# A change to a kernel

A Trainium2 kernel in Tile for eight cores. Each change is traced through the code before it is run; then its result is given, and at the end why.

## The inputs

The reference program's inputs, by name, type and shape, before any split over the cores:

~~~text
x: bfloat16 [2, 128, 256, 256]
L0_conv_W_qkv: bfloat16 [384, 128]
L0_conv_W_out: bfloat16 [128, 128]
L0_conv_rel_height: bfloat16 [23, 32]
L0_conv_rel_width: bfloat16 [23, 32]
L1_conv_w1: bfloat16 [128, 128, 5, 1]
L1_conv_w3: bfloat16 [128, 1, 3, 1]
L1_conv_w4: bfloat16 [128, 3, 1, 8]
~~~

## The kernel

This version passes the check below.

~~~python
import numpy as np
from concourse import mybir, bass
from concourse.libnrt import ArmIdentity, get_dma_mask_from_physical
from concourse.kernels.custom_comms.mesh import tile_mesh_allgather_device
AF = mybir.ActivationFunctionType
OP = mybir.AluOpType
BF = mybir.dt.bfloat16
F32 = mybir.dt.float32
GRP = [list(range(8))]
LOG = {ArmIdentity(k, n=128).logical: ArmIdentity(k, n=128) for k in range(128)}
SCALE = 32 ** -0.5
NEG = -1e30
LIM = 2.0 ** 40
EPS = 1e-5
CORD = [(4, 2), (6, 4), (10, 4), (14, 4), (18, 4), (22, 4), (26, 4), (30, 4), (34, 4), (38, 4), (42, 4), (46, 4), (50, 4), (54, 4), (0, 4), (58, 4), (62, 2)]
NCH = len(CORD)
CW = 1024
def sub8(m):
    bits = [i for i in range(16) if m >> i & 1]
    if len(bits) > 8:
        bits = bits[::2]
    return sum(1 << i for i in bits[:8])
def input_shard_spec():
    return {}
def constants():
    fl = np.zeros((8, 128, 12), np.float32)
    for c in range(8):
        s = c % 4
        fl[c, :, 0] = s > 0
        fl[c, :, 1] = s < 3
        fl[c, :, 2] = s == 0
        fl[c, :, 3] = s == 3
        fl[c, :, 4:] = [(1 / 16 if k // 4 == c // 4 else 0.0) for k in range(8)]
    e = np.zeros((128, 4, 64), np.float32)
    bias = np.zeros((128, 2), np.float32)
    for h in range(4):
        for a in range(6):
            for b in range(10):
                e[32 * h + a, h, a * 10 + b] = 1
                e[32 * h + 6 + b, h, a * 10 + b] = 1
        e[32 * h + 16, h, 60:] = 1
        bias[32 * h + 16] = NEG
        bias[32 * h + 12:32 * h + 16, 0] = NEG
        bias[32 * h + 6:32 * h + 10, 1] = NEG
    blk = np.kron(np.eye(32), np.ones((4, 4))).astype(np.float32)
    return fl, e, bias, blk, np.eye(128, dtype=np.float32)
def kernel(tc, ins, outs):
    nc = tc.nc
    pid = nc.partition_id()
    x, out = ins["x"], outs[0]
    fl_d, e_d, bias_d, blk_d, id_d = [nc.inline_tensor(a, name=n) for a, n in zip(constants(), ("c_fl", "c_e", "c_bias", "c_blk", "c_id"))]
    drecv = nc.dram_tensor("drecv", [7, 8, 128, CW], BF)
    with tc.sbuf_pool(name="pers", bufs=1) as pers:
        xn = pers.tile([128, 68, 256], BF, name="xn")
        ident = pers.tile([128, 128], BF, name="ident")
        blk = pers.tile([128, 128], F32, name="blk")
        flags = pers.tile([128, 12], F32, name="flags")
        eps = pers.tile([128, 1], F32, name="eps")
        WcT = pers.tile([128, 7, 128], BF, name="WcT")
        CcT = pers.tile([128, 4, 128], BF, name="CcT")
        W4 = pers.tile([128, 3, 128], BF, name="W4")
        halo = pers.tile([128, 2, 768], BF, name="halo")
        st2 = pers.tile([128, 33, 6], F32, name="st2")
        nc.scalar.preload_act_table_set("natural_log_exp_and_others")
        nc.vector.memset(eps[:], EPS)
        nc.gpsimd.dma_start(out=flags[:], in_=fl_d[bass.ds(pid, 1), :, :].rearrange("a p f -> (a p) f"))
        nc.gpsimd.dma_start(out=blk[:], in_=blk_d[:, :])
        nc.gpsimd.dma_start(out=ident[:], in_=id_d[:, :])
        def group_stats(pool, psum, sb, tag):
            every = pool.tile([128, 8, 2], F32, name=f"every{tag}")
            tile_mesh_allgather_device(tc, every[:], sb[:], "R p f -> S p R f", replica_groups=GRP)
            w = pool.tile([128, 2, 8], F32, name=f"w{tag}")
            nc.vector.tensor_tensor(out=w[:], in0=every[:].rearrange("p r f -> p f r"),
                                    in1=flags[:, 4:12].unsqueeze(1).to_broadcast([128, 2, 8]), op=OP.mult)
            m2 = pool.tile([128, 2], F32, name=f"m2{tag}")
            nc.vector.tensor_reduce(out=m2[:], in_=w[:], axis=mybir.AxisListType.X, op=OP.add)
            nc.tensor.matmul(psum, lhsT=blk[:], rhs=m2[:], start=True, stop=True)
            mr = pool.tile([128, 2], F32, name=f"mr{tag}")
            ms = pool.tile([128, 2], F32, name=f"ms{tag}")
            nc.vector.tensor_copy(mr[:], psum)
            nc.vector.tensor_tensor(out=ms[:, 0:1], in0=mr[:, 0:1], in1=mr[:, 0:1], op=OP.mult)
            nc.vector.tensor_tensor(out=ms[:, 1:2], in0=mr[:, 1:2], in1=ms[:, 0:1], op=OP.subtract)
            nc.vector.tensor_scalar(out=ms[:, 1:2], in0=ms[:, 1:2], scalar1=0.0, scalar2=None, op0=OP.max)
            nc.scalar.activation(out=ms[:, 0:1], in_=ms[:, 1:2], func=AF.Ln, bias=eps[:], scale=1.0)
            nc.scalar.activation(out=mr[:, 1:2], in_=ms[:, 0:1], func=AF.Exp, scale=-0.5)
            return mr
        with tc.sbuf_pool(name="p1", bufs=1) as p1, tc.sbuf_pool(name="p1b", bufs=2) as p1b:
            b, s = pid // 4, pid % 4
            def rows(at, n):
                return x[bass.ds(b, 1), :, bass.ds(at, n), :].rearrange("b c h w -> c (b h) w")
            for i in range(8):
                nc.sync.dma_start(out=xn[:, 2 + 8 * i:10 + 8 * i], in_=rows(s * 64 + 8 * i, 8))
            nc.sync.dma_start(out=xn[:, 0:2], in_=rows((s * 64 + 254) % 256, 2))
            nc.sync.dma_start(out=xn[:, 66:68], in_=rows((s * 64 + 64) % 256, 2))
            Wqk = p1.tile([32, 4, 128], BF, name="Wqk")
            RT = p1.tile([32, 18], BF, name="RT")
            Wn = p1.tile([128, 4, 128], BF, name="Wn")
            w3n = p1.tile([128, 3], BF, name="w3n")
            w4n = p1.tile([128, 3, 8], BF, name="w4n")
            Eh = p1.tile([128, 4, 64], BF, name="Eh")
            bias = p1.tile([128, 2], F32, name="bias")
            wq = ins["L0_conv_W_qkv"]
            nc.scalar.dma_start(out=Wqk[:], in_=wq[0:128, :].rearrange("(h d) c -> d h c", h=4))
            nc.scalar.dma_start(out=Wn[:, 0:3], in_=wq[:, :].rearrange("(k o) c -> o k c", k=3))
            nc.scalar.dma_start(out=Wn[:, 3], in_=ins["L0_conv_W_out"][:, :])
            with nc.allow_non_contiguous_dma(reason="tiny table"):
                nc.scalar.dma_start(out=RT[:, 0:9], in_=ins["L0_conv_rel_height"][5:22:2, :].rearrange("r d -> d r"))
                nc.scalar.dma_start(out=RT[:, 9:18], in_=ins["L0_conv_rel_width"][5:22:2, :].rearrange("r d -> d r"))
            nc.gpsimd.dma_start(out=Eh[:], in_=e_d[:, :, :])
            nc.gpsimd.dma_start(out=bias[:], in_=bias_d[:, :])
            Tt = p1.tile([128, 4, 18], BF, name="Tt")
            LF = p1.tile([128, 2, 4, 4, 4, 32], BF, name="LF")
            WT = p1.tile([128, 4, 128], BF, name="WT")
            WoT = WT[:, 3]
            WvT = WT[:, 2]
            ones = p1.tile([128, 32], BF, name="ones")
            lnb = p1.tile([128, 1], F32, name="lnb")
            acc = p1.tile([128, 96], F32, name="acc")
            ok = p1.tile([128, 96], F32, name="ok")
            okm = p1.tile([128, 1], F32, name="okm")
            one1 = p1.tile([128, 1], F32, name="one1")
            bad = p1.tile([1, 1], mybir.dt.int32, name="bad")
            ones64 = p1.tile([128, 64], BF, name="ones64")
            nc.gpsimd.memset(one1[:], 1.0)
            nc.gpsimd.memset(ones64[:], 1.0)
            nc.gpsimd.memset(halo[:], 0.0)
            w1n = p1.tile([128, 128, 5], BF, name="w1n")
            w3f = p1.tile([128, 3], F32, name="w3f")
            w3g = p1.tile([128, 3], F32, name="w3g")
            w1k = p1.tile([128, 5, 128], BF, name="w1k")
            tap = p1.tile([128, 5, 128], BF, name="tap")
            Wcn = p1.tile([128, 7, 128], F32, name="Wcn")
            Wcb = p1.tile([128, 4, 128], BF, name="Wcb")
            Ccn = p1.tile([128, 4, 128], BF, name="Ccn")
            zt = [p1.tile([128, 12, 260], BF, name=f"zt{i}") for i in range(2)]
            zus = [p1.tile([128, 4, 16, 64], BF, name=f"zu{i}") for i in range(2)]
            kzs = [p1.tile([128, 4, 16, 64], BF, name=f"kz{i}") for i in range(2)]
            qbs = [p1.tile([128, 4, 2, 512], BF, name=f"qb{i}") for i in range(2)]
            zsave = p1.tile([128, 2, 256], BF, name="zsave")
            knat = p1.tile([128, 68, 260], BF, name="knat")
            nc.vector.memset(lnb[:], 2.0 ** -62)
            nc.vector.memset(ones[:], 1.0)
            nc.vector.memset(LF[:], 0.0)
            nc.gpsimd.memset(qbs[0][:], 0.0)
            nc.gpsimd.memset(qbs[1][:], 0.0)
            for z in zt + [knat]:
                nc.gpsimd.memset(z[:, :, 0:2], 0.0)
                nc.gpsimd.memset(z[:, :, 258:260], 0.0)
            for z in zus + kzs:
                nc.gpsimd.memset(z[:, :, :, 60:64], 0.0)
            with tc.psum_pool(name="pw", bufs=2) as pw, tc.sbuf_pool(name="prep", bufs=1) as prep:
                nc.scalar.dma_start(out=w1n[:], in_=ins["L1_conv_w1"].rearrange("o i k u -> o i (k u)"))
                nc.scalar.dma_start(out=w3n[:], in_=ins["L1_conv_w3"].rearrange("o i s u -> o (i s u)"))
                nc.scalar.dma_start(out=w4n[:], in_=ins["L1_conv_w4"].rearrange("c k u g -> c k (u g)"))
                share = [3, 3, 3, 2, 3, 3, 3, 2]
                NB = sum(share)
                st1 = prep.tile([128, NB, 6], F32, name="st1")
                sa = prep.tile([128, 8, 2], F32, name="sa")
                junk = prep.tile([128, 4, 256], BF, name="junk")
                k = 0
                for i, m in enumerate(share):
                    r0 = 2 + 8 * i
                    for u in range(m):
                        nc.vector.bn_stats(out=st1[:, k], in_=xn[:, r0 + 2 * u:r0 + 2 * u + 2].rearrange("p a b -> p (a b)"))
                        k += 1
                    nc.scalar.activation(out=junk[:, 0:8 - 2 * m], in_=xn[:, r0 + 2 * m:r0 + 8], func=AF.Copy, accum_out=sa[:, i, 0:1])
                    nc.scalar.activation(out=junk[:, 0:8 - 2 * m], in_=xn[:, r0 + 2 * m:r0 + 8], func=AF.Square, accum_out=sa[:, i, 1:2])
                ag = prep.tile([128, 2], F32, name="ag")
                sb = prep.tile([128, 2], F32, name="sb")
                s2 = prep.tile([128, 2], F32, name="s2")
                nc.vector.bn_aggr(out=ag[:], in_=st1[:])
                nc.vector.tensor_tensor(out=sb[:, 0:1], in0=ag[:, 0:1], in1=ag[:, 0:1], op=OP.mult)
                nc.vector.tensor_tensor(out=ag[:, 1:2], in0=ag[:, 1:2], in1=sb[:, 0:1], op=OP.add)
                nc.vector.tensor_reduce(out=s2[:], in_=sa[:].rearrange("p j f -> p f j"), axis=mybir.AxisListType.X, op=OP.add)
                nc.vector.tensor_scalar(out=s2[:], in0=s2[:], scalar1=1 / 16384, scalar2=None, op0=OP.mult)
                nc.vector.scalar_tensor_tensor(out=sb[:], in0=ag[:], scalar=NB / 32, in1=s2[:], op0=OP.mult, op1=OP.add)
                pst = pw.tile([128, 2], F32, name="pst")
                mr = group_stats(p1, pst[:], sb, "a")
                pt = pw.tile([128, 4, 128], F32, name="pt")
                for j in range(4):
                    nc.tensor.matmul(pt[:, j], lhsT=Wn[:, j], rhs=ident[:], start=True, stop=True, skip_group_check=True)
                nc.vector.tensor_scalar(out=WT[:, 0], in0=pt[:, 0], scalar1=SCALE, scalar2=None, op0=OP.mult)
                nc.vector.tensor_copy(WT[:, 1:4], pt[:, 1:4])
                pr = pw.tile([128, 4, 18], F32, name="pr")
                for h in range(4):
                    nc.tensor.matmul(pr[:, h], lhsT=Wqk[:, h], rhs=RT[:], start=True, stop=True, skip_group_check=True)
                nc.vector.tensor_scalar(out=Tt[:], in0=pr[:], scalar1=SCALE, scalar2=None, op0=OP.mult)
                for w in range(2):
                    for a in range(4):
                        nc.vector.tensor_copy(LF[:, w, a, :, :, 0:6], Tt[:, :, 3 - a:9 - a].unsqueeze(1).to_broadcast([128, 4, 4, 6]))
                        nc.vector.tensor_copy(LF[:, w, :, a, :, 6 + 4 * w:12 + 4 * w],
                                              Tt[:, :, 12 - a:18 - a].unsqueeze(1).to_broadcast([128, 4, 4, 6]))
            with tc.psum_pool(name="pj", bufs=3) as pj, tc.psum_pool(name="psS", bufs=3) as psS, tc.psum_pool(name="psO", bufs=1) as psO, \
                    tc.sbuf_pool(name="p3", bufs=3) as p3:
                order = [0, 7, 1, 2, 3, 4, 5, 6]
                krow0 = {0: 0, 7: 0, 1: 4, 2: 4, 3: 4, 4: 4, 5: 4, 6: 4}
                krow1 = {6: 8}
                Fs = {}
                Qs = {}
                def patch(t, base, st):
                    py, px = divmod(st, 2)
                    a = t[:, base + py, px:px + 1]
                    return bass.AP(a.tensor, a.offset, [a.ap[0], [16, 16], [520, 6], [2, 10]])
                def prep_steps(n):
                    wi = order[n]
                    z, zu, kz = zt[n % 2], zus[n % 2], kzs[n % 2]
                    def mkz():
                        lo, hi = (0 if n < 2 else 2), (10 if wi == 6 else 12)
                        if n >= 2:
                            nc.vector.tensor_copy(z[:, 0:2, 2:258], zt[n % 2 if n == 2 else 1 - n % 2][:, 8:10, 2:258])
                        if wi == 6:
                            nc.vector.tensor_copy(z[:, 10:12, 2:258], zsave[:])
                        nc.vector.tensor_scalar(out=z[:, lo:hi, 2:258], in0=xn[:, 8 * wi + lo:8 * wi + hi], scalar1=mr[:, 0:1], scalar2=mr[:, 1:2],
                                                op0=OP.subtract, op1=OP.mult)
                        if wi == 7:
                            nc.vector.tensor_copy(zsave[:], z[:, 2:4, 2:258])
                        if wi == 0:
                            nc.vector.tensor_scalar(out=z[:, 0:2, 2:258], in0=z[:, 0:2, 2:258], scalar1=flags[:, 0:1], scalar2=None, op0=OP.mult)
                        if wi == 7:
                            nc.vector.tensor_scalar(out=z[:, 10:12, 2:258], in0=z[:, 10:12, 2:258], scalar1=flags[:, 1:2], scalar2=None, op0=OP.mult)
                    def mkk(i):
                        pk = pj.tile([128, 512], F32, name="pp")
                        nc.tensor.matmul(pk[:], lhsT=WT[:, 1], rhs=z[:, i:i + 2, 2:258], start=True, stop=True)
                        dst, srcp = knat[:, 8 * wi + i:8 * wi + i + 2, 2:258], pk[:].rearrange("p (a b) -> p a b", a=2)
                        if i % 4:
                            nc.scalar.copy(dst, srcp)
                        else:
                            nc.vector.tensor_copy(dst, srcp)
                    def mkq(st):
                        py, px = divmod(st, 2)
                        if st % 2 == 0:
                            Qs[n, st // 2] = p1b.tile([128, 2, 512], BF, name="qs")
                        qs = Qs[n, st // 2]
                        a = z[:, 2 + py, 2 + px:3 + px]
                        src = bass.AP(a.tensor, a.offset, [a.ap[0], [16, 16], [520, 4], [2, 8]])
                        pq = pj.tile([128, 512], F32, name="pp")
                        nc.tensor.matmul(pq[:], lhsT=WT[:, 0], rhs=src, start=True, stop=True)
                        nc.scalar.copy(qs[:, st % 2], pq[:])
                        if st % 2:
                            for h in range(4):
                                nc.sync.dma_start(out=qbs[st // 2][32 * h:32 * h + 32, h], in_=qs[32 * h:32 * h + 32])
                    def mkf(w, xh):
                        if w == 0 and xh == 0:
                            Fs[n] = p1b.tile([128, 4, 16, 4, 2, 4], BF, name="F")
                        Ff = Fs[n][:].rearrange("p s a x w y -> p (s a) x w y")
                        pf = pj.tile([128, 2, 4, 64], F32, name="pp")
                        for xx in range(2):
                            for yy in range(4):
                                xq = 2 * xh + xx
                                a = z[:, 2 + 2 * xq, 2 + 8 * w + 2 * yy:3 + 8 * w + 2 * yy]
                                src = bass.AP(a.tensor, a.offset, [a.ap[0], [260, 2], [1, 2], [16, 16]])
                                nc.tensor.matmul(pf[:, xx, yy], lhsT=LF[:, w, xq, yy].rearrange("p h f -> p (h f)"),
                                                 rhs=src, start=True, stop=True, skip_group_check=True)
                        nc.scalar.activation(out=Ff[:, :, 2 * xh:2 * xh + 2, w, :].rearrange("p a x y -> p x y a"), in_=pf[:], func=AF.Identity, bias=bias[:, w:w + 1])
                    def mkzu(st):
                        nc.gpsimd.tensor_copy(zu[:, st, :, 0:60].rearrange("p a (r c) -> p a r c", r=6), patch(z, 0, st))
                    def mkkz(st):
                        nc.gpsimd.tensor_copy(kz[:, st, :, 0:60].rearrange("p a (r c) -> p a r c", r=6), patch(knat, 8 * wi, st))
                    ks = [lambda i=i: mkk(i) for i in range(krow0[wi], krow1.get(wi, 12), 2)]
                    early = ks[:2]
                    ks = ks[2:]
                    slots = [ks + [lambda: mkzu(0), lambda: mkzu(1), lambda: mkzu(2), lambda: mkzu(3), lambda: mkkz(0)],
                             [lambda: mkq(0), lambda: mkq(1), lambda: mkf(0, 0), lambda: mkkz(1), lambda: mkkz(2), lambda: mkkz(3)],
                             [lambda: mkf(0, 1), lambda: mkf(1, 0), lambda: mkf(1, 1)],
                             []]
                    late = [lambda: mkq(2), lambda: mkq(3)]
                    return mkz, slots, late, early
                def scores(m, true_max=False):
                    n, st = divmod(m, 4)
                    kz, Qb, F = kzs[n % 2], qbs[st // 2], Fs[n]
                    P = p1b.tile([128, 8, 4, 32], BF, name="P")
                    for g in range(2):
                        S = psS.tile([128, 4, 4, 32], F32, name="S")
                        for h in range(4):
                            for half in range(2):
                                pr0 = 8 * half + 4 * g
                                nc.tensor.matmul(S[64 * half:64 * half + 64, :, h], lhsT=Eh[:, h],
                                                 rhs=F[:, st, pr0:pr0 + 4].rearrange("p a x w y -> p a (x w y)"),
                                                 start=(h == 0), stop=False, skip_group_check=True)
                        for j in range(4):
                            for half in range(2):
                                pr0 = 8 * half + 4 * g + j
                                nc.tensor.matmul(S[64 * half:64 * half + 64, j], lhsT=kz[:, st, pr0],
                                                 rhs=Qb[:, :, st % 2, 32 * pr0:32 * pr0 + 32], start=False,
                                                 stop=(j == 3 and not true_max), skip_group_check=True)
                        if true_max:
                            for half in range(2):
                                R = pj.tile([128, 4, 64], F32, name="pp")
                                for j in range(4):
                                    pr0 = 8 * half + 4 * g + j
                                    nc.tensor.matmul(R[:, j], lhsT=qpair(Qb, st, pr0), rhs=kz[:, st, pr0], start=(j == 0), stop=False, skip_group_check=True)
                                    for h in range(4):
                                        nc.tensor.matmul(R[32 * h:32 * h + 32, j], lhsT=F[:, st, pr0].rearrange("p x w y -> p (x w y)"),
                                                         rhs=Eh[:, h], start=False, stop=(j == 3), skip_group_check=True)
                                mx = p1b.tile([128, 4], F32, name="mx")
                                nc.vector.tensor_reduce(out=mx[:], in_=R[:], axis=mybir.AxisListType.X, op=OP.max)
                                for j in range(4):
                                    dg = p1b.tile([128, 128], BF, name="dg")
                                    nc.vector.tensor_scalar(out=dg[:], in0=ident[:], scalar1=mx[:, j:j + 1], scalar2=-1.0, op0=OP.mult, op1=OP.mult)
                                    nc.tensor.matmul(S[64 * half:64 * half + 64, j].rearrange("p h q -> p (h q)"), lhsT=ones64[:], rhs=dg[:],
                                                     start=False, stop=(j == 3), skip_group_check=True)
                        nc.scalar.activation(out=P[:, 4 * g:4 * g + 4], in_=S[:], func=AF.Exp, accum_out=acc[:, 3 * m + g:3 * m + g + 1])
                    return P
                def qpair(Qb, st, pr0):
                    t = p1b.tile([128, 4, 32], BF, name="qpair")
                    nc.vector.tensor_copy(t[:], Qb[:, :, st % 2, 32 * pr0:32 * pr0 + 32])
                    return t[:].rearrange("p h q -> p (h q)")
                def values(m, g, V):
                    n, st = divmod(m, 4)
                    zu = zus[n % 2]
                    pV = pj.tile([128, 4, 128], F32, name="pp")
                    for j in range(4):
                        for half in range(2):
                            nc.tensor.matmul(pV[64 * half:64 * half + 64, j], lhsT=zu[:, st, 8 * half + 4 * g + j], rhs=WvT,
                                             start=True, stop=True, skip_group_check=True)
                    nc.vector.tensor_copy(V[:, 4 * g:4 * g + 4], pV[:])
                def pv(P, V):
                    OL = psO.tile([128, 2, 512], F32, name="OL")
                    for half in range(2):
                        hp = slice(64 * half, 64 * half + 64)
                        for h in range(4):
                            nc.tensor.matmul(OL[32 * h:32 * h + 32, half, 256:512], lhsT=ones[hp, :], rhs=P[hp, :, h, :],
                                             start=True, stop=False, skip_group_check=True)
                    for j in range(8):
                        for half in range(2):
                            hp = slice(64 * half, 64 * half + 64)
                            for h in range(4):
                                nc.tensor.matmul(OL[32 * h:32 * h + 32, half, 32 * j:32 * j + 32], lhsT=V[hp, j, 32 * h:32 * h + 32],
                                                 rhs=P[hp, j, h, :], start=False, stop=(j == 7), skip_group_check=True)
                    rl = p1b.tile([128, 2, 256], F32, name="rl")
                    nc.scalar.activation(out=rl[:], in_=OL[:, :, 256:512], func=AF.Ln, bias=lnb[:])
                    return OL, rl
                def norm(m, OL, rl):
                    rb = p1b.tile([128, 2, 256], BF, name="rb")
                    nc.scalar.activation(out=rb[:], in_=rl[:], func=AF.Exp, scale=-1.0, accum_out=acc[:, 3 * m + 2:3 * m + 3])
                    On = p1b.tile([128, 16, 4, 8], BF, name="On")
                    nc.vector.tensor_tensor(out=On[:].rearrange("p (h a) x c -> p h (a x c)", h=2), in0=OL[:, :, 0:256], in1=rb[:], op=OP.mult)
                    return On
                def finish(m, On):
                    n, st = divmod(m, 4)
                    wi = order[n]
                    py, px = divmod(st, 2)
                    py_ = pj.tile([128, 4, 16, 8], F32, name="pp")
                    nc.tensor.matmul(py_[:], lhsT=WoT, rhs=On[:].rearrange("p a x c -> p x a c"), start=True, stop=True)
                    a = xn[:, 8 * wi + 2 + py, px:px + 1]
                    xin = bass.AP(a.tensor, a.offset, [a.ap[0], [512, 4], [8, 32], [2, 4]])
                    nc.vector.tensor_tensor(out=xin, in0=py_[:].rearrange("p x a (w y) -> p x (a w) y", w=2), in1=xin, op=OP.add)
                    nc.vector.bn_stats(out=st2[:, m], in_=bass.AP(a.tensor, a.offset, [a.ap[0], [512, 4], [2, 128]]))
                def conv_weights():
                    def a():
                        nc.gpsimd.tensor_copy(w3f[:], w3n[:])
                        nc.gpsimd.tensor_scalar(out=w3g[:], in0=w3f[:], scalar1=-1.0, scalar2=None, op0=OP.mult)
                        nc.gpsimd.tensor_copy(w1k[:], w1n[:].rearrange("p i k -> p k i"))
                        nc.gpsimd.memset(Wcn[:], 0.0)
                    def b(sft):
                        nc.gpsimd.tensor_scalar(out=tap[:], in0=w1k[:], scalar1=w3f[:, sft:sft + 1], scalar2=None, op0=OP.mult)
                        nc.gpsimd.tensor_tensor(out=Wcn[:, sft:sft + 5], in0=tap[:], in1=Wcn[:, sft:sft + 5], op=OP.add)
                    def c():
                        for j, (sft, k) in enumerate([(0, 3), (0, 4), (2, 0), (2, 1)]):
                            nc.gpsimd.tensor_scalar(out=Ccn[:, j], in0=w1k[:, k], scalar1=w3g[:, sft:sft + 1], scalar2=None, op0=OP.mult)
                        nc.gpsimd.tensor_copy(W4[:].rearrange("p k (a g) -> p k a g", g=8),
                                              w4n[:].unsqueeze(2).to_broadcast([128, 3, 16, 8]))
                    def cast(t0, m):
                        nc.gpsimd.tensor_copy(Wcb[:, 0:m], Wcn[:, t0:t0 + m])
                    def d(src, dst, t0, m):
                        pt = pj.tile([128, 4, 128], F32, name="pp")
                        for t in range(m):
                            nc.tensor.matmul(pt[:, t], lhsT=src[:, t], rhs=ident[:], start=True, stop=True, skip_group_check=True)
                        nc.vector.tensor_copy(dst[:, t0:t0 + m], pt[:, 0:m])
                    return [[a], [lambda: b(0)], [lambda: b(1)], [lambda: b(2)], [c, lambda: cast(0, 4)], [lambda: d(Wcb, WcT, 0, 4), lambda: cast(4, 3)],
                            [lambda: d(Wcb, WcT, 4, 3)], [lambda: d(Ccn, CcT, 0, 4)]]
                cw = conv_weights()
                preps = {n: prep_steps(n) for n in range(8)}
                z0, sl0, late0, early0 = preps[0]
                z0()
                for f in early0 + sl0[0][:-5] + [sl0[0][-1], sl0[0][-5]] + sl0[1][0:2] + [sl0[1][2], sl0[2][0], sl0[2][1], sl0[2][2]]:
                    f()
                for f in [sl0[1][3], sl0[0][-4], sl0[1][4], sl0[0][-3], sl0[1][5], sl0[0][-2]]:
                    f()
                preps[1][0]()
                for f in preps[1][3]:
                    f()
                Ps, Vs, Ons = {}, {}, {}
                with tc.manual_schedule():
                    for m in range(34):
                        n, st = divmod(m, 4)
                        work = []
                        if m < 32:
                            if n < 7:
                                work = list(preps[n + 1][1][st])
                            if st == 0:
                                work = preps[n][2] + work
                            if st == 1 and n < 6:
                                work = work + [preps[n + 2][0]]
                            if st == 3 and n < 6:
                                work = work + preps[n + 2][3]
                            if st >= 2 and n >= 1 and cw:
                                work = work + cw.pop(0)
                            Vs[m] = p1b.tile([128, 8, 128], BF, name="V")
                            values(m, 0, Vs[m])
                            Ps[m] = scores(m)
                        if m >= 2:
                            finish(m - 2, Ons.pop(m - 2))
                        for f in work[:1]:
                            f()
                        if m < 32:
                            values(m, 1, Vs[m])
                        if 1 <= m <= 32:
                            olr = pv(Ps.pop(m - 1), Vs.pop(m - 1))
                        for f in work[1:2]:
                            f()
                        if 1 <= m <= 32:
                            Ons[m - 1] = norm(m - 1, *olr)
                        for f in work[2:]:
                            f()
                nc.vector.tensor_scalar(out=ok[:], in0=acc[:], scalar1=LIM, scalar2=None, op0=OP.is_le)
                nc.vector.tensor_reduce(out=okm[:], in_=ok[:], axis=mybir.AxisListType.X, op=OP.min)
                pok = pj.tile([128, 512], F32, name="pp")
                nc.tensor.matmul(pok[0:1, 0:1], lhsT=okm[:], rhs=one1[:], start=True, stop=True)
                nc.vector.tensor_scalar(out=bad[:], in0=pok[0:1, 0:1], scalar1=127.5, scalar2=None, op0=OP.is_le)
                rv = nc.values_load(bad[0:1, 0:1], min_val=0, max_val=1, skip_runtime_bounds_check_because="is_le gives 0 or 1")
                with tc.If(rv != 0, preferred_fallthrough_block=False):
                    for i in range(8):
                        nc.sync.dma_start(out=xn[:, 2 + 8 * i:10 + 8 * i], in_=rows(s * 64 + 8 * i, 8))
                    for n in range(8):
                        mkz, slots, late, early = prep_steps(n)
                        mkz()
                        for f in early + slots[0] + slots[1] + slots[2] + late:
                            f()
                        for st in range(4):
                            m = 4 * n + st
                            V = p1b.tile([128, 8, 128], BF, name="V")
                            values(m, 0, V)
                            values(m, 1, V)
                            P = scores(m, true_max=True)
                            finish(m, norm(m, *pv(P, V)))
        with tc.sbuf_pool(name="p2", bufs=1) as p2, tc.sbuf_pool(name="p2b", bufs=3) as p2b, tc.psum_pool(name="pc", bufs=3) as pc:
            z2 = [p2.tile([128, 3, 260], BF, name="z2t")] + [p2.tile([128, 8, 260], BF, name=f"z2_{w}") for w in range(8)] + \
                [p2.tile([128, 3, 260], BF, name="z2b")]
            ag = p2.tile([128, 2], F32, name="ag2")
            sb = p2.tile([128, 2], F32, name="sb2")
            nc.vector.bn_aggr(out=ag[:], in_=st2[:, 0:32])
            nc.vector.tensor_copy(sb[:, 0:1], ag[:, 0:1])
            nc.vector.tensor_tensor(out=sb[:, 1:2], in0=ag[:, 0:1], in1=ag[:, 0:1], op=OP.mult)
            nc.vector.tensor_tensor(out=sb[:, 1:2], in0=ag[:, 1:2], in1=sb[:, 1:2], op=OP.add)
            for z in z2:
                nc.gpsimd.memset(z[:, :, 0:2], 0.0)
                nc.gpsimd.memset(z[:, :, 258:260], 0.0)
            with tc.manual_schedule(engines={mybir.EngineType.Pool, mybir.EngineType.PE}):
                wz = p2.tile([128, 512], BF, name="wz")
                nc.vector.memset(wz[:], 0.0)
                def warm(n):
                    pw = pc.tile([128, 512], F32, name="pb")
                    for i in range(n):
                        nc.tensor.matmul(pw[:], lhsT=WcT[:, 0], rhs=wz[:], start=True, stop=True)
                warm(16)
                pst = pc.tile([128, 2], F32, name="pa")
                mr = group_stats(p2, pst[:], sb, "b")
                warm(6)
                with tc.collective(replica_groups=GRP, shared_outs=[halo[:]], sems=1, stream="halo") as cc:
                    for arm in tc.SwitchCoreId([mybir.EngineType.Pool], n=128):
                        r = arm.logical % 8
                        base = arm.logical - r
                        for q, there, src in ((r + 1, 0, xn[:, 63:66]), (r - 1, 1, xn[:, 2:5])):
                            if q // 4 == r // 4 and 0 <= q < 8:
                                pa = LOG[base + q].pa
                                cc.remote_dma(halo[:, there], src.rearrange("p a b -> p (a b)"), remote_sem=cc.sems[0], pid=pa.pnc, routing_id=pa.rid,
                                              dma_engine_mask=sub8(get_dma_mask_from_physical(arm.pa.phys, pa.phys)))
                        cc.wait_inc(cc.sems[0], 8 if r % 4 in (0, 3) else 16, acquire=[halo[:]], block_collective=True)
            ng = p2.tile([128, 1], F32, name="ng")
            rf = p2.tile([128, 2], F32, name="rf")
            nc.vector.tensor_scalar(out=rf[:], in0=flags[:, 0:2], scalar1=mr[:, 1:2], scalar2=None, op0=OP.mult)
            nc.vector.tensor_scalar(out=ng[:], in0=mr[:, 0:1], scalar1=mr[:, 1:2], scalar2=-1.0, op0=OP.mult, op1=OP.mult)
            def zhalo(i, k):
                nc.vector.tensor_scalar(out=z2[i][:, :, 2:258], in0=halo[:, k].rearrange("p (r c) -> p r c", r=3),
                                        scalar1=mr[:, 0:1], scalar2=rf[:, k:k + 1], op0=OP.subtract, op1=OP.mult)
            def zmain(w, act=False):
                if act:
                    nc.scalar.activation(out=z2[w + 1][:, :, 2:258], in_=xn[:, 2 + 8 * w:10 + 8 * w], func=AF.Identity, bias=ng[:], scale=mr[:, 1:2])
                else:
                    nc.vector.tensor_scalar(out=z2[w + 1][:, :, 2:258], in0=xn[:, 2 + 8 * w:10 + 8 * w], scalar1=mr[:, 0:1], scalar2=mr[:, 1:2],
                                            op0=OP.subtract, op1=OP.mult)
            def zrow(r, c0):
                if r < 0:
                    return z2[0][:, r + 3, c0:c0 + 256]
                if r >= 64:
                    return z2[9][:, r - 64, c0:c0 + 256]
                return z2[1 + r // 8][:, r % 8, c0:c0 + 256]
            zc = p2.tile([128, 4, 256], BF, name="zc")
            def zedge(js):
                for j in js:
                    r, f = [(0, 2), (1, 2), (62, 3), (63, 3)][j]
                    nc.vector.tensor_scalar(out=zc[:, j], in0=zrow(r, 2), scalar1=flags[:, f:f + 1], scalar2=None, op0=OP.mult)
            zmain(0)
            zmain(1, True)
            for w in range(2, 8):
                zmain(w)
            zedge([0, 1, 2, 3])
            zhalo(0, 0)
            zhalo(9, 1)
            def zmm(ps, r, c0, lhsT, start, stop):
                if r % 8 == 7 or r == -1:
                    for i in range(2):
                        nc.tensor.matmul(ps[:, i], lhsT=lhsT, rhs=zrow(r + i, c0), start=start and i == 0, stop=stop and i == 1, skip_group_check=True)
                else:
                    t = z2[0][:, r + 3:r + 5] if r < 0 else z2[9][:, r - 64:r - 62] if r >= 64 else z2[1 + r // 8][:, r % 8:r % 8 + 2]
                    nc.tensor.matmul(ps[:], lhsT=lhsT, rhs=t[:, :, c0:c0 + 256], start=start, stop=stop, skip_group_check=True)
            def och(c):
                r0, n = CORD[c]
                return xn[:, 2 + r0:2 + r0 + n].rearrange("p a b -> p (a b)")
            for r0, nr in CORD:
                for r in range(r0, r0 + nr, 2):
                    pa = pc.tile([128, 2, 256], F32, name="pa")
                    pb = pc.tile([128, 2, 256], F32, name="pb")
                    for k in range(3):
                        zmm(pb, r, 2 * k, W4[:, k], k == 0, k == 2)
                    t4 = p2b.tile([128, 512], BF, name="t4")
                    nc.scalar.copy(t4[:], pb[:].rearrange("p a b -> p (a b)"))
                    edge = r in (0, 62)
                    for t in range(7):
                        zmm(pa, r + t - 3, 2, WcT[:, t], t == 0, t == 6 and not edge)
                    if edge:
                        i0 = 0 if r == 0 else 2
                        for i in range(2):
                            nc.tensor.matmul(pa[:, 0 if r == 0 else 1], lhsT=CcT[:, i0 + i], rhs=zc[:, i0 + i], start=False, stop=i == 1, skip_group_check=True)
                    pr = p2b.tile([128, 512], BF, name="pr")
                    nc.vector.tensor_tensor(out=pr[:], in0=pa[:].rearrange("p a b -> p (a b)"), in1=t4[:], op=OP.mult)
                    xr = xn[:, 2 + r:4 + r].rearrange("p a b -> p (a b)")
                    nc.vector.tensor_tensor(out=xr, in0=pr[:], in1=xr, op=OP.add)
            recv = p2.tile([128, 7, 8, CW], BF, name="recv")
            ov = out.rearrange("b c h w -> b c (h w)")
            def slot(k, c):
                w = CORD[c][1] * 256
                if c == NCH - 1:
                    return recv[:, k, 0, w:2 * w]
                return drecv[k, c // 2, :, 0:w] if c % 2 else recv[:, k, c // 2, 0:w]
            def landed(c):
                w = CORD[c][1] * 256
                if c == NCH - 1:
                    return recv[:, :, 0, w:2 * w]
                return drecv[:, c // 2] if c % 2 else recv[:, :, c // 2, 0:w]
            with tc.collective(replica_groups=GRP, shared_outs=[recv[:], drecv[:]], sems=NCH, stream="gather") as cc:
                for arm in tc.SwitchCoreId([mybir.EngineType.Pool, mybir.EngineType.SP], n=128):
                    r = arm.logical % 8
                    pa0 = LOG[arm.logical - r].pa
                    if r == 0:
                        cc.wait_entry_barrier(synchronizes=[recv[:], drecv[:]])
                        for c, (r0, nr) in enumerate(CORD):
                            nc.sync.dma_start(out=ov[0, :, bass.ds(r0 * 256, nr * 256)], in_=och(c))
                            cc.wait_inc(cc.sems[c], 56, acquire=[landed(c)], block_collective=True)
                            for k in range(1, 8):
                                bb, ss = divmod(k, 4)
                                nc.sync.dma_start(out=ov[bb, :, bass.ds(ss * 16384 + r0 * 256, nr * 256)], in_=slot(k - 1, c))
                    else:
                        mask = sub8(get_dma_mask_from_physical(arm.pa.phys, pa0.phys))
                        for c in range(NCH):
                            cc.remote_dma(slot(r - 1, c), och(c), remote_sem=cc.sems[c],
                                          pid=pa0.pnc, routing_id=pa0.rid, dma_engine_mask=mask)
~~~

## The check

Each version is built for the chip and then run in the instruction-level simulator with its race detector on. The run must end, and the outputs must be finite and agree with the reference within bounds. A version can fail by a data race, a semaphore race, a deadlock, NaN or inf, wrong values, a read of memory that it has not written, or a refusal by the build. The simulator fills memory that was never written with NaN and refuses most reads of bytes that still belong to an earlier tile. Tile gives a tile its slot at its first write; tiles of one tag take their slots in the order in which the code first writes them, while other ready work may be reordered; a deadlock over slots is found when the kernel is built. The race detector takes semaphore waits and drains, with what follows from them, as order. Queue order serves between TensorE's matmuls and transposes, except in the row-tile case below; on another engine it does not order a compute instruction's write after an earlier compute instruction's read, whatever the distance. It also counts as data races, when nothing orders them, two engines on one PSUM bank and 32-partition quadrant, reads included; two matmuls from different row tiles of one tiling mode into one bank and quadrant; and two Pool instructions in which different Q7 cores both read or both write the same 16 partitions, the cores being counted from each operand's start partition. A wait on an engine's compute instruction covers its earlier compute instructions. Most reads of SBUF or PSUM bytes last written under another tensor's name are refused, padding included.

## Change 1, to the kernel above

~~~diff
--- before.py
+++ after.py
@@ -61,6 +61,9 @@
         W4 = pers.tile([128, 3, 128], BF, name="W4")
         halo = pers.tile([128, 2, 768], BF, name="halo")
         st2 = pers.tile([128, 33, 6], F32, name="st2")
+        ag = pers.tile([128, 2], F32, name="ag2")
+        sb = pers.tile([128, 2], F32, name="sb2")
+        wz = pers.tile([128, 512], BF, name="wz")
         nc.scalar.preload_act_table_set("natural_log_exp_and_others")
         nc.vector.memset(eps[:], EPS)
         nc.gpsimd.dma_start(out=flags[:], in_=fl_d[bass.ds(pid, 1), :, :].rearrange("a p f -> (a p) f"))
@@ -122,6 +125,7 @@
             bad = p1.tile([1, 1], mybir.dt.int32, name="bad")
             ones64 = p1.tile([128, 64], BF, name="ones64")
             nc.gpsimd.memset(one1[:], 1.0)
+            nc.gpsimd.memset(wz[:], 0.0)
             nc.gpsimd.memset(ones64[:], 1.0)
             nc.gpsimd.memset(halo[:], 0.0)
             w1n = p1.tile([128, 128, 5], BF, name="w1n")
@@ -346,6 +350,11 @@
                     xin = bass.AP(a.tensor, a.offset, [a.ap[0], [512, 4], [8, 32], [2, 4]])
                     nc.vector.tensor_tensor(out=xin, in0=py_[:].rearrange("p x a (w y) -> p x (a w) y", w=2), in1=xin, op=OP.add)
                     nc.vector.bn_stats(out=st2[:, m], in_=bass.AP(a.tensor, a.offset, [a.ap[0], [512, 4], [2, 128]]))
+                def own_stats():
+                    nc.vector.bn_aggr(out=ag[:], in_=st2[:, 0:32])
+                    nc.vector.tensor_copy(sb[:, 0:1], ag[:, 0:1])
+                    nc.vector.tensor_tensor(out=sb[:, 1:2], in0=ag[:, 0:1], in1=ag[:, 0:1], op=OP.mult)
+                    nc.vector.tensor_tensor(out=sb[:, 1:2], in0=ag[:, 1:2], in1=sb[:, 1:2], op=OP.add)
                 def conv_weights():
                     def a():
                         nc.gpsimd.tensor_copy(w3f[:], w3n[:])
@@ -419,6 +428,7 @@
                 nc.tensor.matmul(pok[0:1, 0:1], lhsT=okm[:], rhs=one1[:], start=True, stop=True)
                 nc.vector.tensor_scalar(out=bad[:], in0=pok[0:1, 0:1], scalar1=127.5, scalar2=None, op0=OP.is_le)
                 rv = nc.values_load(bad[0:1, 0:1], min_val=0, max_val=1, skip_runtime_bounds_check_because="is_le gives 0 or 1")
+                own_stats()
                 with tc.If(rv != 0, preferred_fallthrough_block=False):
                     for i in range(8):
                         nc.sync.dma_start(out=xn[:, 2 + 8 * i:10 + 8 * i], in_=rows(s * 64 + 8 * i, 8))
@@ -434,29 +444,22 @@
                             values(m, 1, V)
                             P = scores(m, true_max=True)
                             finish(m, norm(m, *pv(P, V)))
+                    own_stats()
         with tc.sbuf_pool(name="p2", bufs=1) as p2, tc.sbuf_pool(name="p2b", bufs=3) as p2b, tc.psum_pool(name="pc", bufs=3) as pc:
             z2 = [p2.tile([128, 3, 260], BF, name="z2t")] + [p2.tile([128, 8, 260], BF, name=f"z2_{w}") for w in range(8)] + \
                 [p2.tile([128, 3, 260], BF, name="z2b")]
-            ag = p2.tile([128, 2], F32, name="ag2")
-            sb = p2.tile([128, 2], F32, name="sb2")
-            nc.vector.bn_aggr(out=ag[:], in_=st2[:, 0:32])
-            nc.vector.tensor_copy(sb[:, 0:1], ag[:, 0:1])
-            nc.vector.tensor_tensor(out=sb[:, 1:2], in0=ag[:, 0:1], in1=ag[:, 0:1], op=OP.mult)
-            nc.vector.tensor_tensor(out=sb[:, 1:2], in0=ag[:, 1:2], in1=sb[:, 1:2], op=OP.add)
             for z in z2:
                 nc.gpsimd.memset(z[:, :, 0:2], 0.0)
                 nc.gpsimd.memset(z[:, :, 258:260], 0.0)
             with tc.manual_schedule(engines={mybir.EngineType.Pool, mybir.EngineType.PE}):
-                wz = p2.tile([128, 512], BF, name="wz")
-                nc.vector.memset(wz[:], 0.0)
                 def warm(n):
                     pw = pc.tile([128, 512], F32, name="pb")
                     for i in range(n):
                         nc.tensor.matmul(pw[:], lhsT=WcT[:, 0], rhs=wz[:], start=True, stop=True)
-                warm(16)
+                warm(4)
                 pst = pc.tile([128, 2], F32, name="pa")
                 mr = group_stats(p2, pst[:], sb, "b")
-                warm(6)
+                warm(12)
                 with tc.collective(replica_groups=GRP, shared_outs=[halo[:]], sems=1, stream="halo") as cc:
                     for arm in tc.SwitchCoreId([mybir.EngineType.Pool], n=128):
                         r = arm.logical % 8
@@ -492,12 +495,11 @@
                     r, f = [(0, 2), (1, 2), (62, 3), (63, 3)][j]
                     nc.vector.tensor_scalar(out=zc[:, j], in0=zrow(r, 2), scalar1=flags[:, f:f + 1], scalar2=None, op0=OP.mult)
             zmain(0)
-            zmain(1, True)
-            for w in range(2, 8):
-                zmain(w)
-            zedge([0, 1, 2, 3])
-            zhalo(0, 0)
-            zhalo(9, 1)
+            zmain(1)
+            zmain(2, True)
+            todo = {1: [lambda: zmain(3, True)], 2: [lambda: zmain(4)], 4: [lambda: zmain(5, True)], 6: [lambda: zmain(6)],
+                    8: [lambda: zmain(7, True)], 10: [lambda: zedge([0, 1])], 11: [lambda: zhalo(0, 0)], 12: [lambda: zedge([2, 3])],
+                    13: [lambda: zhalo(9, 1)]}
             def zmm(ps, r, c0, lhsT, start, stop):
                 if r % 8 == 7 or r == -1:
                     for i in range(2):
@@ -508,7 +510,9 @@
             def och(c):
                 r0, n = CORD[c]
                 return xn[:, 2 + r0:2 + r0 + n].rearrange("p a b -> p (a b)")
-            for r0, nr in CORD:
+            for c, (r0, nr) in enumerate(CORD):
+                for f in todo.pop(c, []):
+                    f()
                 for r in range(r0, r0 + nr, 2):
                     pa = pc.tile([128, 2, 256], F32, name="pa")
                     pb = pc.tile([128, 2, 256], F32, name="pb")
~~~

### Trace

1. The diff, in order.
   - `pers` gains `ag` (name "ag2", [128,2] F32), `sb` ("sb2", the same shape) and `wz` ([128,512] BF).
   - The zeroing of `wz` moves from VectorE in `p2` to `nc.gpsimd.memset(wz[:], 0.0)` near the top of `p1`.
   - A nested `own_stats()` holds the four VectorE lines that reduce `st2[:, 0:32]` into `ag` and `sb`.
   - `own_stats()` is called after `values_load`, and again as the last line inside `tc.If`.
   - The `p2` tiles `ag`, `sb`, `wz` and their four lines go away.
   - `warm(16)`/`warm(6)` become `warm(4)`/`warm(12)`.
   - `zmain`, `zedge` and `zhalo` are spread over the conv loop through `todo`, with ScalarE for w = 2, 3, 5, 7.

2. Space. Three tiles add 32 + 32 + 1024 = 1088 bytes per partition to `pers`, giving about 44,224.
   - `p1` comes to about 120,992 and `p1b` to 2 × 14,880 = 29,760. With `prep` at about 2,752 the sum is 197,728.
   - The usable size is about 208 KiB, so about 15 KB remain.
   - In the last phase the same bytes left `p2`, so that total does not grow. Space closes.

3. `wz`. Pool zeroes all 512 columns under the name `wz` in `pers`, which lives to the end. `warm` reads `rhs=wz[:]` with `lhsT=WcT[:, 0]`. It is an SBUF write by Pool, which is legal. `WcT` is written by `d(Wcb, WcT, 0, 4)` in the main loop. The PSUM tag "pb" is still taken once per `warm` call. Different counts change only repeated overwrites with start=True. Closed.

4. `todo` against what the conv reads. A chunk row pair r reads z rows r−3 to r+4.
   - c=0 (r=4): rows 1..8, from `zmain(0)` and `zmain(1)`, both before the loop.
   - c=2 (r=10, 12): up to row 16, in w=2, also done before the loop.
   - c=4 (r=18, 20): up to 24, w=3, done at c=1.
   - c=6: up to 32, w=4, done at c=2. c=8: up to 40, w=5, done at c=4.
   - c=10: up to 48, w=6, done at c=6. c=12: up to 56, w=7, done at c=8.
   - c=14 (r=0, 2): rows −3.., `zhalo(0, 0)` at 11 and `zedge([0, 1])` at 10.
   - c=15 (r=58, 60): row 64, `zhalo(9, 1)` at 13. c=16 (r=62): `zedge([2, 3])` at 12.
   Every producer is traced before its first reader.

5. Could the in-place `xr` write overtake a late `zmain`? `zmain(3)` reads local rows 24..31 at c=1, and the first write there is c=5. `zmain(4)` reads 32..39 at c=2, written from c=7. `zmain(5)` reads 40..47 at c=4, written from c=9. `zmain(6)` reads 48..55 at c=6, written from c=11. `zmain(7)` reads 56..63 at c=8, written from c=13. Each read is traced first, and Tile tracks the write-after-read across ScalarE and VectorE. The z values are of unmodified `xn`.

6. Halo sends read local rows 61..63 and 0..2. The first conv writes to those are c=14 (rows 0..3) and c=15 (58..61), later than both `zhalo` calls. The order is unchanged in kind, since those writes were already traced after the send.

7. ScalarE `zmain(…, True)` uses `bias=ng[:]` and `scale=mr[:, 1:2]`, both [128,1] and both written before the loop. `AF.Identity` was already used this way. Legal.

8. `own_stats` order. The last `finish` is m−2 = 31 at m=33, so `st2[:, 0:32]` is complete at the first call. In the If branch `finish` rewrites `st2`, and the second call refreshes the result. The sequence is right provided `ag` and `sb` are the tiles meant.

9. Which tiles are they? `own_stats` takes `ag` and `sb` from the enclosing `kernel` when it is called. A `with` block opens no Python scope. Between the new `pers` lines and the call, the kept code in the `prep` block runs `ag = prep.tile([128, 2], F32, name="ag")` and `sb = prep.tile([128, 2], F32, name="sb")`. Those assignments rebind the same two variables of `kernel`. The diff renames neither. In the old code the names were bound again in `p2` just before use, and those lines are now removed.

10. So `own_stats` writes `prep`'s tiles, and `group_stats(p2, pst[:], sb, "b")` sends `prep`'s `sb`. The tiles "ag2" and "sb2" are never touched. The block `with tc.psum_pool(name="pw", bufs=2) as pw, tc.sbuf_pool(name="prep", bufs=1) as prep:` ends before `pj` opens. Both calls therefore access tiles whose pool has been closed, one of them inside a conditional block.

11. Does any line keep those bytes alive? None does. `p3` sits over that space but holds no tile.
    - By the sums above, `prep`'s `ag` and `sb` lie near byte 197,600.
    - That is where `p2`'s `recv` ends and `p2b` begins, so later pools claim the bytes while `sb` is still to be read by the second allgather.
    - A release depends on all accessors, yet here the pool was given back before the last accessors were traced, some of them in a later block.

12. How does that surface? A builder that checks tile lifetimes refuses the access. If it instead delays the release, `p2` could wait for `sb`, whose last reader writes `every` in `p2`: a cycle if waits are per pool. If it does neither, the values can even be right, because nothing is seen to overwrite `sb` before its read. The Trainium skill does not say which, and the builder's handling is not printed.

13. Weighing. The schedule changes in the conv loop close on the row counts. The fault is the rebinding of `ag` and `sb`, which is certain on every schedule and met while the kernel is traced, before any simulation. The forecast is a refusal by the build over tiles used after their pool closed, with a build-time slot deadlock as the next likeliest form.

Verdict before the run: the build refuses it (chance of passing: 13 in 100).

### Result

The version deadlocked.

~~~text
concourse.bass_interp.DeadlockException: Deadlock detected!
Core 0, ins I-310, BassTilePoolBoundary (release boundary of pool prep) from kernel.py::155 deadlocked waiting for instruction I-16352, InstRemoteDMABroadcastHostgenTriggerAnt from custom_comms/mesh.py::144 to complete in instruction I-310
Core 0, ins I-16300, BassTilePoolBoundary (alloc boundary of pool p2) from kernel.py::448 deadlocked waiting for instruction I-310, BassTilePoolBoundary (release boundary of pool prep) from kernel.py::155 to complete in instruction I-16300
Core 0, ins I-16303, BassTilePoolBoundary (alloc boundary of pool p2b) from kernel.py::448 deadlocked waiting for instruction I-310, BassTilePoolBoundary (release boundary of pool prep) from kernel.py::155 to complete in instruction I-16303
Core 0, ins I-16319, InstMemset from kernel.py::452 deadlocked waiting for instruction I-16300, BassTilePoolBoundary (alloc boundary of pool p2) from kernel.py::448 to complete in instruction I-16319
Core 0, ins I-16320, InstMemset from kernel.py::453 deadlocked waiting for instruction I-16300, BassTilePoolBoundary (alloc boundary of pool p2) from kernel.py::448 to complete in instruction I-16320
Core 0, ins I-16321, InstMemset from kernel.py::452 deadlocked waiting for instruction I-16300, BassTilePoolBoundary (alloc boundary of pool p2) from kernel.py::448 to complete in instruction I-16321
Core 0, ins I-16322, InstMemset from kernel.py::453 deadlocked waiting for instruction I-16300, BassTilePoolBoundary (alloc boundary of pool p2) from kernel.py::448 to complete in instruction I-16322
~~~

## Trying a fix

Steps 9 and 10 found this fault, and step 12 its cycle: `prep`'s release I-310 waits for remote DMA I-16352, likely the second allgather's send of `sb`, while `p2`'s allocation I-16300 waits for I-310. Distinct names for the `pers` tiles cure all uses.

~~~diff
--- before.py
+++ after.py
@@ -62,6 +62,6 @@
         halo = pers.tile([128, 2, 768], BF, name="halo")
         st2 = pers.tile([128, 33, 6], F32, name="st2")
-        ag = pers.tile([128, 2], F32, name="ag2")
-        sb = pers.tile([128, 2], F32, name="sb2")
+        ag2 = pers.tile([128, 2], F32, name="ag2")
+        sb2 = pers.tile([128, 2], F32, name="sb2")
         wz = pers.tile([128, 512], BF, name="wz")
         nc.scalar.preload_act_table_set("natural_log_exp_and_others")
@@ -352,8 +352,8 @@
                     nc.vector.bn_stats(out=st2[:, m], in_=bass.AP(a.tensor, a.offset, [a.ap[0], [512, 4], [2, 128]]))
                 def own_stats():
-                    nc.vector.bn_aggr(out=ag[:], in_=st2[:, 0:32])
-                    nc.vector.tensor_copy(sb[:, 0:1], ag[:, 0:1])
-                    nc.vector.tensor_tensor(out=sb[:, 1:2], in0=ag[:, 0:1], in1=ag[:, 0:1], op=OP.mult)
-                    nc.vector.tensor_tensor(out=sb[:, 1:2], in0=ag[:, 1:2], in1=sb[:, 1:2], op=OP.add)
+                    nc.vector.bn_aggr(out=ag2[:], in_=st2[:, 0:32])
+                    nc.vector.tensor_copy(sb2[:, 0:1], ag2[:, 0:1])
+                    nc.vector.tensor_tensor(out=sb2[:, 1:2], in0=ag2[:, 0:1], in1=ag2[:, 0:1], op=OP.mult)
+                    nc.vector.tensor_tensor(out=sb2[:, 1:2], in0=ag2[:, 1:2], in1=sb2[:, 1:2], op=OP.add)
                 def conv_weights():
                     def a():
@@ -459,5 +459,5 @@
                 warm(4)
                 pst = pc.tile([128, 2], F32, name="pa")
-                mr = group_stats(p2, pst[:], sb, "b")
+                mr = group_stats(p2, pst[:], sb2, "b")
                 warm(12)
                 with tc.collective(replica_groups=GRP, shared_outs=[halo[:]], sems=1, stream="halo") as cc:
~~~

The last accessors of `prep`'s tiles now lie in its own block, so its release no longer waits for the second allgather, and `p2` can open. Both `own_stats()` calls and that allgather use tiles of `pers`, which stays open to the end. The patch adds no bytes beyond the three tiles already counted. The remaining risk is a fault in the conditional rewrite or the spread `zmain` calls that the deadlock hid; their row counts close, so passing is likely. Chance of passing: 86 in 100.

The patched version passed the check.

The run confirms that naming the tiles apart removes the cycle, and that the spread `zmain`, `zedge` and `zhalo` calls pass along with it; no run tested either `own_stats()` call alone, and the patched version was not run on a chip. The patch cures the fault for the check, adds no order and gives up no part of the change. Renaming the two `prep` tiles in their own block would do as well.

## Why change 1 failed

The rule is that by default a pool's release boundary waits for every accessor of its tiles, those traced after the pool closed included, and a pool over the same space waits for that release. It comes from the message. The printed lines do not show the edge that closes the cycle, from I-16352 back to `p2`; it is inferred from `every`, which `group_stats(p2, pst[:], sb, "b")` takes from `p2` and the allgather writes. Before the change the names were bound again in `p2` just before use, so `prep` had no accessor after its block and its release could not depend on `p2`.

On a chip. The build stops while the instructions are being ordered, so no program exists and nothing reaches a chip.

The trace in hindsight. Steps 9 and 10 found the cause, and step 12 wrote down the cycle that occurred: "`p2` could wait for `sb`, whose last reader writes `every` in `p2`: a cycle if waits are per pool". Step 13 then put a refusal first and the deadlock second, assuming a lifetime check at closed pools that no printed line shows. Its "met while the kernel is traced" is also wrong for the failure: I-16352 is numbered after the allocation of `p2`, so tracing had gone past both `own_stats` calls without a refusal. Step 11's "A release depends on all accessors" already pointed to a release that waits, and `p2` lies over `prep`'s bytes, so the cycle could have been ranked first.

Step 11's "None does" is false in effect: the release boundary of `prep` held the bytes, as I-310 shows. Its "later pools claim the bytes" and "the pool was given back before the last accessors were traced" fall with it, since I-16300 and I-16303 were still waiting for I-310.

Step 8 left its proviso open, and step 9 settled it. The row counts of steps 4 and 5 hold when recounted, and the patched version, which keeps that schedule, passed. Row 24, for one, lies in w=3, traced at c=1 and first read at c=4. Step 4's "w=2, also done before the loop" holds through `zmain(2, True)`.

To carry over. When a tile moves to an outer pool and a nested function uses it, search the whole enclosing function for other assignments to that name before the call. If one names a tile of an inner pool, ask whether any later access of that tile needs a pool that is allocated over the inner pool's space.
